# Two-layer decoder with self, cross and gated linear attention and expert layers

A Trainium2 kernel in raw Bass, and a series of changes to it. Each change is traced through the code, then its result is given.

The kernel runs a two-layer decoder over four sequences of 512 rows, in six phases with hand-written semaphores between the engines. In the first phase `u` counts 256 units, 64 per sequence `b`; `s` is the step inside a sequence, `g` the head pair and `j` the step inside the pair, and the tensor, scalar and vector engines walk the same `u` loop, each with its own order of calls. The tensor engine hands out PSUM banks 6 and 7 in turn through `take_next`, which waits for the reader recorded for the bank's previous use; scores use banks 0 to 2. The scalar engine evacuates banks and takes exponentials, and the vector engine does maxima, operand splits and layer norms, whose scratch is `mv` and `lnv`. While sequence `b` is in attention, `tail(b - 1, s)` finishes the projection, residual sum and norm of the sequence before it.

## The inputs

The reference program's inputs, by name, type and shape:

~~~text
x: float32 [4, 512, 128]
ctx_1024: float32 [4, 77, 128]
L0_attn_ln_gamma: float32 [128]
L0_attn_ln_beta: float32 [128]
L0_attn_Wq: float32 [128, 1024]
L0_attn_Wk: float32 [128, 1024]
L0_attn_Wv: float32 [128, 1024]
L0_attn_Wo: float32 [1024, 128]
L0_xattn_Wq: float32 [128, 1024]
L0_xattn_bq: float32 [1024]
L0_xattn_Wk: float32 [128, 1024]
L0_xattn_bk: float32 [1024]
L0_xattn_Wv: float32 [128, 1024]
L0_xattn_bv: float32 [1024]
L0_xattn_Wo: float32 [1024, 128]
L0_xattn_bo: float32 [128]
L0_xattn_ln_gamma: float32 [128]
L0_xattn_ln_beta: float32 [128]
L0_ffn_router_w: float32 [8, 128]
L0_ffn_w1: float32 [8, 512, 128]
L0_ffn_b1: float32 [8, 512]
L0_ffn_w2: float32 [8, 128, 512]
L0_ffn_b2: float32 [8, 128]
L1_attn_Wq: float32 [128, 1024]
L1_attn_Wk: float32 [128, 1024]
L1_attn_Wv: float32 [128, 1024]
L1_attn_Wg: float32 [128, 1024]
L1_attn_Wa: float32 [128, 16]
L1_attn_ba: float32 [16]
L1_attn_Wo: float32 [1024, 128]
L1_attn_gn_w: float32 [1024]
L1_attn_gn_b: float32 [1024]
L1_xattn_Wq: float32 [128, 512]
L1_xattn_Wk: float32 [128, 512]
L1_xattn_Wv: float32 [128, 512]
L1_xattn_Wo: float32 [512, 128]
L1_xattn_bo: float32 [128]
L1_ffn_Wr: float32 [128, 8]
L1_ffn_br: float32 [8]
L1_ffn_W1: float32 [8, 128, 256]
L1_ffn_b1: float32 [8, 256]
L1_ffn_W2: float32 [8, 256, 128]
L1_ffn_b2: float32 [8, 128]
~~~

## The kernel

This version passes the check below. Parts that the changes do not touch are left out, as marked.

~~~python
from contextlib import ExitStack
import concourse.bass as bass
from concourse import mybir
P = 128
ALU = mybir.AluOpType
ACT = mybir.ActivationFunctionType
AX = mybir.AxisListType.X
F32 = mybir.dt.float32
BF16 = mybir.dt.bfloat16
U32 = mybir.dt.uint32
F32R = mybir.dt.float32r
NB = 4
S = 512
NT = S // P
D = 128
DH = 64
C = 77
H = 16
NPAIR = H // 2
HX1 = 8
E = 8
FT0 = 4
FT1 = 2
EPS = 1e-5
UNITS = H * NT
PB, PC, PD, PE_, PF = 4, 8, 12, 16, 20
WORKS = 24
WORK = 27296
PW = H * C + P - C + 1
COLS = {}
# ... lines 31 to 35 left out
NCOLS = _n
ROWS = {"xg": (0, 128), "xb": (128, 256), "ba": (256, 272), "br": (272, 280)}
NROWS = 280
CONSTS = {"ident": (0, 128), "upto": (128, 256), "after": (256, 384), "block": (384, 512), "iota": (512, 520),
          "sel": (520, 536), "mask": (536, 1048), "heads": (1048, 1050)}
NCONSTS = 1050
def decoder(nc, T):
    with ExitStack() as ctx:
        def sb(name, shape, dt=F32):
            return ctx.enter_context(nc.sbuf_tensor(name, shape, dt))
        sems = {}
        def sem(name):
            if name not in sems:
                sems[name] = ctx.enter_context(nc.semaphore(name))
            return sems[name]
        bank = [ctx.enter_context(nc.psum_tensor(f"bank{i}", [P, S], F32)) for i in range(8)]
        x_all = sb("x_all", [P, NB * NT, D])
        xT_all = sb("xT_all", [P, NB, S])
        yT = sb("yT", [P, S])
        res = sb("res", [P, NT, D])
        OT = sb("OT", [P, NPAIR, S])
        W0 = sb("W0", [P, 8192])
# ... lines 58 to 72 left out
        with nc.sbuf_tensor("split", [P, 12 * S], F32R) as split:
            pass
        work = sb("work", [P, WORK])
        HALF = (slice(0, DH), slice(DH, P))
        def col(name, i=0):
            return cols[:, COLS[name][0] + i:COLS[name][0] + i + 1]
# ... lines 79 to 82 left out
        iota = cst[:, 512:520]
        def carve(at, n, count=1):
            return [work[:, at + i * n:at + (i + 1) * n] for i in range(count)], at + n * count
        (xn,), a = carve(12 * S, S)
        xnT = [W1[:, 4096 + i * S:4096 + (i + 1) * S] for i in range(2)]
        q1A, q2A, k1A = ([split[:, (4 * i + j) * S:(4 * i + j + 1) * S] for j in range(4)] for i in range(3))
# ... lines 89 to 127 left out
        wsel_b = [wselC[:, i * 256:(i + 1) * 256].bitcast(BF16) for i in range(2)]
        lsel_b = [lselD[:, i * 256:(i + 1) * 256].bitcast(BF16) for i in range(2)]
        spl_r = sb("spl_r", [16, S])
        spl_m = sb("spl_m", [16, S], BF16)
        def v3(ap, n):
            return ap.rearrange("p (n k) -> p n k", n=n)
        wqA, wkA, wvA, woA = (W0[:, i * 1024:(i + 1) * 1024] for i in range(4))
        wqB, wkB, wvB, woB = (W1[:, i * 1024:(i + 1) * 1024] for i in range(4))
        w1C, w2C = W0[:, 0:4096], W0[:, 4096:8192]
        wqD, wkD, wvD, wgD, woD = (W1[:, i * 1024:(i + 1) * 1024] for i in range(5))
        wqE, wkE, wvE, woE = (W0[:, i * 512:(i + 1) * 512] for i in range(4))
        w1F, w2F = W1[:, 0:2048], W1[:, 2048:4096]
        ctxT = sb("ctxT", [P, NB * C])
        def out_w(ph):
            return {0: woA, 1: woB, 3: woD, 4: woE}[ph]
        def o_slot(w, p):
            if w // NB == 3:
                s = (8 * (w % NB) + p) % 12
                return OT[:, s, :] if s < 8 else oxD[s - 8]
            return OT[:, p, :]
        CROSS = {1: dict(n="B", w0=PB, np=NPAIR, wq=wqB, wk=wkB, wv=wvB, bias=True),
                 4: dict(n="E", w0=PE_, np=HX1 // 2, wq=wqE, wk=wkE, wv=wvE, bias=False)}
        MOE = {2: dict(n="C", w0=PC, ft=FT0, w1=w1C, w2=w2C, b1="b1_0", r=0, func=ACT.Gelu),
               5: dict(n="F", w0=PF, ft=FT1, w1=w1F, w2=w2F, b1="b1_1", r=1, func=ACT.Relu)}
        TAIL = {0: (10, 15, 16, 16, 22), 1: (1, 3, 4, 5, 8), 2: (3, 5, 6, 8, 11), 3: (4, 5, 6, 6, 7),
                4: (1, 3, 4, 5, 8), 5: (3, 5, 6, 8, 11)}
        def cross_tail(tail, w0, u):
            for b in range(NB - 1):
                k = u - 4 * b - 6
                if 0 <= k < 4:
                    for s in range(2 * k, 2 * k + 2):
                        tail(w0 + b, s)
        def tail_steps(w):
            if w // NB in (1, 4) and w % NB < NB - 1:
                return (0, 2, 4, 5, 6)
            return (0, 1, 2, 2, 3) if w == PD - 1 else TAIL[min((w + 1) // NB, 5)]
        def out_pieces(w):
            return 4 if w < NB - 1 else 1
        y_ready, yT_ready, yt_ready = sem("y_ready"), sem("yT_ready"), sem("yt_ready")
        x_ready, xTp_ready, xT_ready = sem("x_ready"), sem("xTp_ready"), sem("xT_ready")
        dve_chain, act_chain, pool_chain = sem("dve_chain"), sem("act_chain"), sem("pool_chain")
        dma_in = {k: sem("dma_" + k) for k in ("x", "small", "A", "B", "C", "D", "E", "F", "out")}
        consts_ready = sem("consts_ready")
        def loaded(eng, what, n=1):
            eng.wait_ge(dma_in[what], 16 * n)
        DMA_COUNT = {"x": 4, "small": 7, "A": 4, "B": 5, "C": 2, "D": 5, "E": 4, "F": 2}
        ENDS = {0: [("a_pv", 32), ("a_o", 32)],
                1: [("B_s", 16)],
                2: [("y_ready", 12), ("C_hw", 128)],
                3: [("y_ready", 15), ("d_og", 32)],
                4: [("E_s", 16)]}
        def enter(eng, ph):
            for name, value in ENDS[ph - 1]:
                eng.wait_ge(sem(name), value)
        owner = {}
        where = {}
        def take(pe, i, reader, value):
            if i in owner:
                s, n = owner[i]
                pe.wait_ge(s, n)
            owner[i] = (reader, value)
            return bank[i]
        turn = [0]
        def take_next(pe, key, reader, value):
            i = 6 + turn[0] % 2
            turn[0] += 1
            where[key] = bank[i]
            return take(pe, i, reader, value)
        block_ctx = ctx.enter_context(nc.Block())
        @block_ctx.sync
        def _(sp):
            sp.dma_start(x_all[:, 0:4, :], T["x"][0].rearrange("(t p) d -> p t d", p=P)).then_inc(dma_in["x"], 16)
            sp.dma_start(cst[:, 0:520], T["consts"][:, 0:520]).then_inc(dma_in["small"], 16)
            sp.dma_start(work[:, 26000:26530], T["consts"][:, 520:1050]).then_inc(dma_in["small"], 16)
# ... lines 202 to 204 left out
            for b in range(1, NB):
                sp.dma_start(x_all[:, 4 * b:4 * b + 4, :], T["x"][b].rearrange("(t p) d -> p t d", p=P))\
                    .then_inc(dma_in["x"], 16)
            sp.dma_start(v3(woA, 8), T["L0_attn_Wo"].rearrange("(n p) d -> p n d", p=P)).then_inc(dma_in["A"], 16)
# ... lines 209 to 233 left out
            for b in range(NB):
                sp.wait_ge(x_ready, PF + b + 1)
                sp.dma_start(T["out"][b].rearrange("(t p) d -> p t d", p=P), x_all[:, 4 * b:4 * b + 4, :])\
                    .then_inc(dma_in["out"], 16)
            sp.wait_ge(dma_in["out"], 16 * NB)
        @block_ctx.tensor
        def _(pe):
            mm = nc.tensor.matmul
            def tail(w, s, last=False):
                ph = w // NB
                at = tail_steps(w)
                k, pieces = s - at[0], out_pieces(w)
                if 0 <= k < pieces and ph in (0, 1, 3, 4):
                    n = 4 if ph == 4 else 8
                    if k == 0:
                        pe.wait_ge(sem({0: "a_o", 1: "B_o", 3: "d_og", 4: "E_o"}[ph]), n * (w % NB + 1))
                        take_next(pe, ("y", w), yT_ready, w + 1)
                    for p in range(k * n // pieces, (k + 1) * n // pieces):
                        m = mm(where["y", w][:, :], out_w(ph)[:, p * P:(p + 1) * P], o_slot(w, p),
                               start=(p == 0), stop=(p == n - 1))
                    if k == pieces - 1:
                        m.then_inc(y_ready, 1)
                if s == at[1]:
                    pe.wait_ge(yT_ready, w + 1)
                    out = take_next(pe, ("yt", w), sem("sum_done"), w + 1)
                    for t in range(NT):
                        m = nc.tensor.transpose(out[:, t * P:(t + 1) * P], yT[:, t * P:(t + 1) * P], ident)
                    m.then_inc(yt_ready, 1)
                if s == at[4] and w < PF:
                    pe.wait_ge(x_ready, w + 1)
                    out = take_next(pe, ("xT", w), xT_ready, w + 1)
                    b = w % NB
                    for t in range(NT):
                        m = nc.tensor.transpose(out[:, t * P:(t + 1) * P], x_all[:, 4 * b + t, :], ident)
                    m.then_inc(xTp_ready, 1)
            def a_norm_T(b):
                pe.wait_ge(sem("a_xn"), b + 1)
                out = take_next(pe, ("a_xn", b), sem("a_xnT"), b + 1)
                for t in range(NT):
                    m = nc.tensor.transpose(out[:, t * P:(t + 1) * P], v3(xn, NT)[:, t, :], ident)
                m.then_inc(sem("a_xnp"), 1)
            def a_v(b, hf, t):
                n = 8 * b + 4 * hf + t
                pe.wait_ge(sem("a_xnT"), b + 1)
                out = take_next(pe, ("a_v", n), sem("a_vs"), n + 1)
                mm(out[:, :], xnT[b % 2][:, t * P:(t + 1) * P], wvA[:, hf * S:(hf + 1) * S], start=True, stop=True)\
                    .then_inc(sem("a_vp"), 1)
            def a_qk(g, w, ready, done):
                b, p = g // 8, g % 8
                pe.wait_ge(sem("a_xnT"), b + 1)
                out = take_next(pe, (ready, g), sem(done), g + 1)
                mm(out[:, :], w[:, p * P:(p + 1) * P], xnT[b % 2], start=True, stop=True).then_inc(sem(ready), 1)
            def a_scores(u):
                g, hh, t = u // 8, (u // 4) % 2, u % 4
# ... lines 288 to 293 left out
                k = k1A[i]
                mm(out[:, :], q1A[i][:, t * P:(t + 1) * P], k, start=True, stop=False)
                mm(out[:, :], q2A[i][:, t * P:(t + 1) * P], k, start=False, stop=True).then_inc(sem("a_s"), 1)
            def a_turn(u):
                pe.wait_ge(sem("a_n"), u + 1)
                out = take(pe, 3 + u % 2, sem("a_pt"), u + 1)
                for k in range(NT):
                    m = nc.tensor.transpose(out[:, k * P:(k + 1) * P], pA[u % 5][:, k * P:(k + 1) * P], ident)
                m.then_inc(sem("a_t"), 1)
            def a_out(g, k):
                b, p = g // 8, g % 8
                if k == 0:
                    pe.wait_ge(sem("a_pt"), 8 * g + 8)
                    pe.wait_ge(sem("a_vs"), 8 * b + 4 * (p // 4) + 4)
                    take(pe, 5, sem("a_o"), g + 1)
                for hh in range(2):
                    m = mm(bank[5][hh * DH:(hh + 1) * DH, :], v3(vA[p // 4], NT)[:, k, (2 * (p % 4) + hh) * DH:(2 * (p % 4) + hh + 1) * DH],
                           v3(ptA[(2 * g + hh) % 4], NT)[:, k, :], start=(k == 0), stop=(k == NT - 1))
                if k == NT - 1:
                    m.then_inc(sem("a_pv"), 1)
            loaded(pe, "small", 7)
            loaded(pe, "A", 4)
            a_norm_T(0)
            a_qk(0, wkA, "a_kp", "a_ke")
            a_qk(0, wqA, "a_qp", "a_qe")
            for t in range(NT):
                a_v(0, 0, t)
            NU = NB * UNITS
            for u in range(NU + 9):
                b, s, g, j = u // UNITS, u % UNITS, u // 8, u % 8
                if u < NU:
                    if b:
                        tail(b - 1, s)
                    if s == 24 and b + 1 < NB:
                        a_norm_T(b + 1)
                    if j == 0 and g + 1 < 32:
                        a_qk(g + 1, wkA, "a_kp", "a_ke")
                    if j == 1 and g + 1 < 32:
                        a_qk(g + 1, wqA, "a_qp", "a_qe")
                    if 48 <= s < 56 and s % 2 and b + 1 < NB:
                        a_v(b + 1, 0, (s - 48) // 2)
                    if 16 <= s < 24 and s % 2:
                        a_v(b, 1, (s - 16) // 2)
                    a_scores(u)
                if 4 <= u < NU + 4:
                    a_turn(u - 4)
                if u >= 13:
                    h, k = divmod(u - 13, 8)
                    if k < NT and h < 32:
                        a_out(h, k)
            def cross_kv(c):
                n = c["n"]
                for p in range(c["np"]):
                    out = take_next(pe, (n + "k", p), sem(n + "_ks"), p + 1)
                    mm(out[:, 0:NB * C], c["wk"][:, p * P:(p + 1) * P], ctxT[:, :], start=True, stop=True)\
                        .then_inc(sem(n + "_kp"), 1)
                nh = c["np"] * P // S
                for i in range(NB * nh):
                    b, hf = i // nh, i % nh
                    out = take_next(pe, (n + "v", i), sem(n + "_vs"), i + 1)
                    mm(out[0:C, :], ctxT[:, b * C:(b + 1) * C], c["wv"][:, hf * S:(hf + 1) * S], start=True, stop=True)\
                        .then_inc(sem(n + "_vp"), 1)
            def cross_q(c, b):
                n, np_ = c["n"], c["np"]
                pe.wait_ge(xT_ready, c["w0"] - NB + b + 1)
                for p in range(np_):
                    k = np_ * b + p
                    out = take_next(pe, (n + "q", k), sem(n + "_qs"), k + 1)
                    mm(out[:, :], c["wq"][:, p * P:(p + 1) * P], xT_all[:, b, :], start=True, stop=True)\
                        .then_inc(sem(n + "_qp"), 1)
            def cross_scores(c, b, t):
# ... lines 365 to 370 left out
                for p in range(np_):
# ... lines 372 to 374 left out
                    m = mm(out[:, (p % 3) * 2 * C:(p % 3 + 1) * 2 * C],
                           v3(qTB, NPAIR)[:, p, t * P:(t + 1) * P], kd, start=True, stop=True)
                m.then_inc(sem(n + "_s"), 1)
            def cross_turn(c, b, t):
# ... lines 379 to 389 left out
            def cross_out(c, b):
# ... lines 391 to 395 left out
                for p in range(np_):
                    k = np_ * b + p
                    out = take_next(pe, (n + "o", k), sem(n + "_o"), k + 1)
                    for hh in range(2):
                        h = 2 * p + hh
                        m = mm(out[hh * DH:(hh + 1) * DH, :], v3(vcB, NB)[:, b, h * DH:(h + 1) * DH],
                               v3(ptB, H)[:, h, :], start=True, stop=True)
                    m.then_inc(sem(n + "_pv"), 1)
            def cross(ph):
# ... lines 405 to 425 left out
            def moe_logits(m_, b):
                n, r = m_["n"], m_["r"]
                pe.wait_ge(xT_ready, m_["w0"] - NB + b + 1)
                out = take_next(pe, (n + "lg", b), sem(n + "_lg"), b + 1)
                for t in range(NT):
                    m = mm(out[:, t * E:(t + 1) * E], xT_all[:, b, t * P:(t + 1) * P], rw[:, r * E:(r + 1) * E],
                           start=True, stop=True)
                m.then_inc(sem(n + "_lgp"), 1)
            def moe_wT(m_, b):
                n = m_["n"]
                pe.wait_ge(sem(n + "_wt"), b + 1)
                out = take_next(pe, (n + "wT", b), sem(n + "_sel"), b + 1)
                for t in range(NT):
                    m = nc.tensor.transpose(out[0:E, t * P:(t + 1) * P], rt[:, 11, t, :], ident)
                m.then_inc(sem(n + "_wTp"), 1)
            def moe_h(m_, i):
                n, steps = m_["n"], E * m_["ft"]
                b, s = i // steps, i % steps
                pe.wait_ge(xT_ready, m_["w0"] - NB + b + 1)
                out = take(pe, i % 3, sem(n + "_h"), i + 1)
                mm(out[:, :], m_["w1"][:, s * P:(s + 1) * P], xT_all[:, b, :], start=True, stop=True)\
                    .then_inc(sem(n + "_hp"), 1)
# ... lines 448 to 486 left out
            def d_alpha(b):
                pe.wait_ge(xT_ready, PC + b + 1)
                out = take_next(pe, ("d_al", b), sem("d_z"), b + 1)
                for t in range(NT):
                    m = mm(out[:, t * H:(t + 1) * H], xT_all[:, b, t * P:(t + 1) * P], rw[:, 16:32], start=True, stop=True)
                m.then_inc(sem("d_al"), 1)
            def d_sums(b):
# ... lines 494 to 499 left out
                mm(out[:, 0:64], upto, spD[3], start=True, stop=True)
                mm(out[:, 64:128], after, spD[3], start=True, stop=True).then_inc(sem("d_lcp"), 1)
            def d_v(b, hf, t):
                n = 8 * b + 4 * hf + t
                out = take_next(pe, ("d_v", n), sem("d_vs"), n + 1)
                mm(out[:, :], xT_all[:, b, t * P:(t + 1) * P], wvD[:, hf * S:(hf + 1) * S], start=True, stop=True)\
                    .then_inc(sem("d_vp"), 1)
            def d_decays(g):
# ... lines 508 to 515 left out
                for hh in range(2):
                    out = take(pe, 1 - hh, sem("d_dm"), 2 * g + hh + 1)
                    mm(out[:, :], sel[:, 2 * p + hh:2 * p + hh + 1].to_broadcast([P, P]), lsel_b[b % 2],
                       start=True, stop=False)
                    mm(out[:, :], ident_b[:, :], mask[:, :], start=False, stop=True).then_inc(sem("d_la"), 1)
            def d_proj(g, i):
                b, p = g // 8, g % 8
                pe.wait_ge(xT_ready, PC + b + 1)
                reader = (sem("d_silu"), 2 * g + i + 1) if i < 2 else (sem("d_th"), g + 1)
                out = take_next(pe, ("d_p", g, i), *reader)
                mm(out[:, :], (wqD, wkD, wgD)[i][:, p * P:(p + 1) * P], xT_all[:, b, :], start=True, stop=True)\
                    .then_inc(sem("d_gp_" if i == 2 else "d_pp"), 1)
# ... lines 528 to 535 left out
            def d_kturn(g):
                pe.wait_ge(sem("d_silu"), 2 * g + 2)
                out = take(pe, 4, sem("d_kd"), g + 1)
                for c in range(NT):
                    m = nc.tensor.transpose(out[:, c * P:(c + 1) * P], kTD[g % 2][:, c * P:(c + 1) * P], ident)
                m.then_inc(sem("d_kt"), 1)
# ... lines 542 to 566 left out
            def d_mean(k, i):
                pe.wait_ge(sem("d_gs"), 2 * k + i + 1)
                out = take_next(pe, ("d_gn", 2 * k + i), sem("d_gr"), 2 * k + i + 1)
                src = gnD[0][:, 4 * (k % 2):4 * (k % 2) + 4] if i == 0 else gnD[2][:, 0:4]
                mm(out[:, 0:4], block, src, start=True, stop=True).then_inc(sem("d_gp"), 1)
            def phase_d():
                loaded(pe, "D", DMA_COUNT["D"])
# ... lines 574 to 621 left out
        def _(act):
            A = nc.scalar.activation
            chain = [0]
            def link(ins):
                chain[0] += 1
                ins.then_inc(act_chain, 1)
                act.wait_ge(act_chain, chain[0])
            def tail(w, s):
                ph, b = w // NB, w % NB
                at = tail_steps(w)
                if s == at[0] + out_pieces(w) - 1:
                    act.wait_ge(y_ready, w + 1)
                    if w:
                        act.wait_ge(yt_ready, w)
                    src = bank[5] if ph in (2, 5) else where["y", w]
                    if ph in (1, 4):
                        A(yT[:, :], src[:, :], ACT.Identity, bias=col("bo0" if ph == 1 else "bo1")).then_inc(yT_ready, 1)
                    else:
                        A(yT[:, :], src[:, :], ACT.Copy).then_inc(yT_ready, 1)
                if s == at[4] and w < PF:
                    act.wait_ge(xTp_ready, w + 1)
                    A(xT_all[:, b, :], where["xT", w][:, :], ACT.Copy).then_inc(xT_ready, 1)
            def a_norm_T(b):
                act.wait_ge(sem("a_xnp"), b + 1)
                if b >= 2:
                    act.wait_ge(sem("a_kp"), 8 * (b - 1))
                    act.wait_ge(sem("a_vp"), 8 * (b - 1))
                A(xnT[b % 2], where["a_xn", b][:, :], ACT.Identity, bias=col("ln_b"), scale=col("ln_g"))\
                    .then_inc(sem("a_xnT"), 1)
            def a_v(b, hf, t):
                n = 8 * b + 4 * hf + t
                act.wait_ge(sem("a_vp"), n + 1)
                if b and t == 0:
                    act.wait_ge(sem("a_pv"), 8 * b - 8 + 4 * hf + 4)
                A(v3(vA[hf], NT)[:, t, :], where["a_v", n][:, :], ACT.Copy).then_inc(sem("a_vs"), 1)
            def a_evac(g, proj, dst, free, done, scale):
                act.wait_ge(sem(proj), g + 1)
                if g:
                    act.wait_ge(sem(free), g)
                A(dst, where[proj, g][:, :], ACT.Copy, scale=scale).then_inc(sem(done), 1)
            def a_k(g):
                a_evac(g, "a_kp", ktA, "a_ks", "a_ke", 1.0)
            def a_q(g):
                if g:
                    act.wait_ge(sem("a_qd"), g)
                a_evac(g, "a_qp", qtA, "a_qs", "a_qe", 0.125)
            def a_qdup(g, hh):
                act.wait_ge(sem("a_qe"), g + 1)
                if g >= 2:
                    act.wait_ge(sem("a_s"), 8 * (g - 1))
                m = A(q2A[2 * (g % 2) + hh][HALF[1 - hh], :], qtA[HALF[hh], :], ACT.Copy)
                if hh:
                    m.then_inc(sem("a_qd"), 1)
            def a_exp(u):
                act.wait_ge(sem("a_mx"), u + 1)
                if u >= 5:
                    act.wait_ge(sem("a_t"), u - 4)
                A(pA[u % 5], bank[u % 3][:, :], ACT.Exp, bias=nmax[:, u % 8:u % 8 + 1],
                  accum_out=rsum[0][:, u % 8:u % 8 + 1]).then_inc(sem("a_e"), 1)
            def a_pt(u):
                h = u // 4
                act.wait_ge(sem("a_t"), u + 1)
                if u >= 16 and u % 8 == 0:
                    act.wait_ge(sem("a_pv"), u // 8 - 1)
                A(v3(ptA[h % 4], NT)[:, :, (u % 4) * P:(u % 4 + 1) * P], v3(bank[3 + u % 2][:, :], NT), ACT.Copy)\
                    .then_inc(sem("a_pt"), 1)
            loaded(act, "small", 7)
            a_norm_T(0)
            a_k(0)
            a_q(0)
            a_qdup(0, 0)
            a_qdup(0, 1)
            for t in range(NT):
                a_v(0, 0, t)
            NU = NB * UNITS
            for u in range(NU + 4):
                b, s, g, j = u // UNITS, u % UNITS, u // 8, u % 8
                if u < NU:
                    if b:
                        tail(b - 1, s)
                    if s == 24 and b + 1 < NB:
                        a_norm_T(b + 1)
                    if 48 <= s < 56 and s % 2 and b + 1 < NB:
                        a_v(b + 1, 0, (s - 48) // 2)
                    if 16 <= s < 24 and s % 2:
                        a_v(b, 1, (s - 16) // 2)
                    a_exp(u)
                    if g + 1 < 32:
                        if j == 0:
                            a_k(g + 1)
                        if j == 1:
                            a_q(g + 1)
                        if j in (3, 4):
                            a_qdup(g + 1, j - 3)
                if u >= 4:
                    a_pt(u - 4)
            def cross_v(c):
                n = c["n"]
                nh = c["np"] * P // S
                act.wait_ge(sem(n + "_zero"), 2)
                for i in range(NB * nh):
                    act.wait_ge(sem(n + "_vp"), i + 1)
                    b, hf = i // nh, i % nh
                    A(v3(vcB, NB)[0:C, b, hf * S:(hf + 1) * S], where[n + "v", i][0:C, :], ACT.Copy)\
                        .then_inc(sem(n + "_vs"), 1)
            def cross_q(c, b):
# ... lines 728 to 730 left out
                for p in range(np_):
                    k = np_ * b + p
                    act.wait_ge(sem(n + "_qp"), k + 1)
                    src = where[n + "q", k][:, :]
                    if c["bias"]:
                        i = A(v3(qTB, NPAIR)[:, p, :], src, ACT.Identity, bias=col("bq", p))
                    else:
                        i = A(v3(qTB, NPAIR)[:, p, :], src, ACT.Copy)
                    i.then_inc(sem(n + "_qs"), 1)
            def cross_exp(c, b, t):
                n = c["n"]
                u = NT * b + t
                hs = 2 * c["np"]
                act.wait_ge(sem(n + "_sub"), u + 1)
                p = pB[u % 3][:, 0:hs * C]
                A(p, p, ACT.Exp, scale=0.125).then_inc(sem(n + "_e"), 1)
# ... lines 747 to 778 left out
            def moe_exp(m_, b):
                n = m_["n"]
                act.wait_ge(sem(n + "_d"), b + 1)
                if n == "C":
                    A(lnv[:, 4, :], lnv[:, 3, :], ACT.Exp).then_inc(sem(n + "_e"), 1)
                else:
                    A(rt[:, 2, :, :], rt[:, 1, :, :], ACT.Exp).then_inc(sem(n + "_e"), 1)
# ... lines 786 to 800 left out
            def d_softplus(b):
                act.wait_ge(sem("d_az"), b + 1)
                link(A(spD[2], spD[1], ACT.Exp, scale=-1.0))
                A(spD[2], spD[2], ACT.Ln, bias=1.0).then_inc(sem("d_ln"), 1)
            def d_kdec(b):
                act.wait_ge(sem("d_lcs"), b + 1)
                if b >= 2:
                    act.wait_ge(sem("d_kd"), 8 * (b - 1))
                A(kdecD[b % 2], lcD[b % 2][:, 64:128], ACT.Exp, scale=-1.0).then_inc(sem("d_kdec"), 1)
            def d_v(b, hf, t):
                n = 8 * b + 4 * hf + t
                act.wait_ge(sem("d_vp"), n + 1)
                if b and t == 0:
                    act.wait_ge(sem("d_pv"), 8 * b - 8 + 4 * hf + 4)
                A(v3(vD[hf], NT)[:, t, :], where["d_v", n][:, :], ACT.Copy).then_inc(sem("d_vs"), 1)
# ... lines 816 to 833 left out
            def d_tanh(g, i):
                src = where["d_p", g, i][:, :]
                if i < 2:
                    act.wait_ge(sem("d_pp"), 2 * g + i + 1)
                    if g:
                        act.wait_ge(sem("d_silu"), 2 * g - 1 + i)
                    A(tqD[i], src, ACT.Tanh, scale=0.5).then_inc(sem("d_tq"), 1)
                else:
                    act.wait_ge(sem("d_gp_"), g + 1)
                    if g >= 8:
                        act.wait_ge(sem("d_og"), g - 7)
                    A(thD[g % 8], src, ACT.Tanh, scale=0.5).then_inc(sem("d_th"), 1)
            def d_o(g):
                act.wait_ge(sem("d_pv"), g + 1)
                act.wait_ge(sem("d_bs"), g + 1)
                if g >= 12:
                    act.wait_ge(y_ready, PD + (g - 12) // 8 + 1)
                elif g == 0:
                    act.wait_ge(y_ready, PB + 4)
                A(o_slot(PD + g // 8, g % 8), bank[5][:, :], ACT.Copy).then_inc(sem("d_o"), 1)
# ... lines 854 to 887 left out
            phase_d()
            cross(4)
            moe(5)
            for s in range(32):
                tail(WORKS - 1, s)
        @block_ctx.vector
        def _(dve):
            V = nc.vector
            chain = [0]
            def link(ins):
                chain[0] += 1
                ins.then_inc(dve_chain, 1)
                dve.wait_ge(dve_chain, chain[0])
            def ln_stats(src):
                for t in range(NT):
                    i = V.bn_stats(bn[:, t, :], src[:, t, :])
                link(i)
                for t in range(NT):
                    i = V.bn_aggr(mv[:, t, :], bn[:, t, :])
                link(i)
                link(V.tensor_scalar(lnv[:, 0, :], mv[:, :, 1], EPS, None, ALU.add))
            def rsqrt(var, tmp, y):
                link(V.tensor_scalar(tmp.bitcast(U32), var.bitcast(U32), 1, None, ALU.logical_shift_right))
                link(V.tensor_scalar(y.bitcast(U32), tmp.bitcast(U32), -1.0, 1597463007.0, ALU.mult, ALU.add))
                for _ in range(4):
                    link(V.tensor_tensor(tmp, y, y, ALU.mult))
                    link(V.scalar_tensor_tensor(out=tmp, in0=tmp, scalar=-0.5, in1=var, op0=ALU.mult, op1=ALU.mult))
                    link(V.scalar_tensor_tensor(out=y, in0=tmp, scalar=1.5, in1=y, op0=ALU.add, op1=ALU.mult))
            def ln_apply(src, dst):
                rsqrt(lnv[:, 0, :], lnv[:, 2, :], lnv[:, 1, :])
                for t in range(NT):
                    i = V.tensor_scalar(dst[:, t, :], src[:, t, :], mv[:, t, 0:1], lnv[:, 1, t:t + 1],
                                        ALU.subtract, ALU.mult)
                return i
            def tail(w, s):
                ph, b = w // NB, w % NB
                at = tail_steps(w)
                x = x_all[:, 4 * b:4 * b + 4, :]
                if s == at[1]:
                    dve.wait_ge(yt_ready, w + 1)
                    V.tensor_tensor(res[:, :, :], x, v3(where["yt", w][:, :], NT), ALU.add).then_inc(sem("sum_done"), 1)
                    dve.wait_ge(sem("sum_done"), w + 1)
                    ln_stats(res)
                if ph == 1:
                    if s == at[2]:
                        link(ln_apply(res, res))
                        g, bb = (rows[:, ROWS[k][0]:ROWS[k][1]].unsqueeze(1).to_broadcast([P, NT, D]) for k in ("xg", "xb"))
                        link(V.tensor_tensor(res[:, :, :], res[:, :, :], g, ALU.mult))
                        link(V.tensor_tensor(res[:, :, :], res[:, :, :], bb, ALU.add))
                        link(V.tensor_tensor(res[:, :, :], res[:, :, :], x, ALU.add))
                        ln_stats(res)
                    if s == at[3]:
                        ln_apply(res, x).then_inc(x_ready, 1)
                elif s == at[2]:
                    ln_apply(res, x).then_inc(x_ready, 1)
            def split_rows(src, n, dst):
                link(V.tensor_copy(dst[0:n, :], src))
                link(V.tensor_tensor(spl_r[0:n, :], src, dst[0:n, :], ALU.subtract))
                link(V.tensor_copy(spl_m[0:n, :], spl_r[0:n, :]))
                V.tensor_copy(dst[32:32 + n, :], spl_m[0:n, :])
                return V.tensor_tensor(dst[64:64 + n, :], spl_r[0:n, :], spl_m[0:n, :], ALU.subtract)
            def a_split(g, step):
                for hh in range(2):
                    i, own, other = 2 * (g % 2) + hh, HALF[hh], HALF[1 - hh]
                    if step == 1:
                        if hh == 0:
                            dve.wait_ge(sem("a_ke"), g + 1)
                            if g >= 2:
                                dve.wait_ge(sem("a_s"), 8 * (g - 1))
                        m = V.tensor_copy(k1A[i][own, :], ktA[own, :])
                    if step == 2:
                        m = V.tensor_tensor(k1A[i][other, :], ktA[own, :], k1A[i][own, :].bitcast(F32), ALU.subtract)
                    if step == 3:
                        if hh == 0:
                            dve.wait_ge(sem("a_qe"), g + 1)
                        m = V.tensor_copy(q1A[i][own, :], qtA[own, :])
                    if step == 4 + hh:
                        m = V.tensor_tensor(q2A[i][own, :], qtA[own, :], q1A[i][own, :].bitcast(F32), ALU.subtract)
                    if step == 6:
                        m = V.tensor_copy(q1A[i][other, :], q2A[i][own, :].bitcast(F32))
                if step == 2:
                    m.then_inc(sem("a_ks"), 1)
                elif step == 6:
                    m.then_inc(sem("a_qs"), 1)
                elif step != 4:
                    link(m)
            def a_max(u):
                dve.wait_ge(sem("a_s"), u + 1)
                if u >= 8:
                    dve.wait_ge(sem("a_e"), u - 7)
                V.tensor_reduce(nmax[:, u % 8:u % 8 + 1], bank[u % 3][:, :], AX, ALU.max, negate=True)\
                    .then_inc(sem("a_mx"), 1)
            def a_norm(u):
                r = slice(u % 8, u % 8 + 1)
                dve.wait_ge(sem("a_e"), u + 1)
                if u >= 8:
                    dve.wait_ge(sem("a_n"), u - 7)
                V.reciprocal(rsum[1][:, r], rsum[0][:, r]).then_inc(sem("a_r"), 1)
            def a_o(g):
                b = g // 8
                dve.wait_ge(sem("a_pv"), g + 1)
                if b and g % 8 == 0:
                    dve.wait_ge(y_ready, b)
                V.tensor_copy(OT[:, g % 8, :], bank[5][:, :]).then_inc(sem("a_o"), 1)
            loaded(dve, "small", 7)
            V.tensor_copy(ident_b[:, :], ident)
            V.tensor_copy(sel[:, :], work[:, 26000:26016])
            V.tensor_copy(heads[:, :], work[:, 26528:26530])
            V.tensor_copy(mask[:, :], work[:, 26016:26528]).then_inc(consts_ready, 1)
            loaded(dve, "x", 4)
            ln_stats(x_all[:, 0:4, :])
            ln_apply(x_all[:, 0:4, :], v3(xn, NT)).then_inc(sem("a_xn"), 1)
            for step in range(1, 7):
                a_split(0, step)
            NU = NB * UNITS
            for u in range(NU + 1):
                b, s, g, j = u // UNITS, u % UNITS, u // 8, u % 8
                if u < NU:
                    if b:
                        tail(b - 1, s)
                    if b + 1 < NB and s == 22:
                        ln_stats(x_all[:, 4 * b + 4:4 * b + 8, :])
                    if b + 1 < NB and s == 23:
                        dve.wait_ge(sem("a_xnp"), b + 1)
                        ln_apply(x_all[:, 4 * b + 4:4 * b + 8, :], v3(xn, NT)).then_inc(sem("a_xn"), 1)
                    a_max(u)
                if 1 <= u < NU + 1:
                    a_norm(u - 1)
                if 1 <= j <= 6 and g + 1 < 32:
                    a_split(g + 1, j)
                if j == 1 and g >= 2:
                    a_o(g - 2)
            a_o(30)
            a_o(31)
            def cross_k(c):
                n = c["n"]
                dve.wait_ge(sem(n + "_zero"), 1)
                kd = kdB.rearrange("p (q b h c) -> p q b h c", q=NPAIR, b=NB, h=2)
                for p in range(c["np"]):
                    dve.wait_ge(sem(n + "_kp"), p + 1)
                    src = where[n + "k", p]
                    for hh in range(2):
                        r = slice(hh * DH, (hh + 1) * DH)
                        s_ = src[r, 0:NB * C].rearrange("p (b c) -> p b c", b=NB)
                        if c["bias"]:
                            i = V.tensor_scalar(kd[r, p, :, hh, :], s_, col("bk", p)[r, :], None, ALU.add)
                        else:
                            i = V.tensor_copy(kd[r, p, :, hh, :], s_)
                    i.then_inc(sem(n + "_ks"), 1)
            def cross_sub(c, b, t):
                n, np_ = c["n"], c["np"]
                u = NT * b + t
                dve.wait_ge(sem(n + "_s"), u + 1)
                m = statB[u % 2]
                parts = [(q, min(3, np_ - 3 * q)) for q in range((np_ + 2) // 3)]
                for q, k in parts:
# ... lines 1044 to 1062 left out
            def cross_o(c, b):
# ... lines 1064 to 1066 left out
                for p in range(np_):
                    k = np_ * b + p
                    dve.wait_ge(sem(n + "_pv"), k + 1)
                    src = where[n + "o", k][:, :]
                    if c["bias"]:
                        i = V.tensor_scalar(OT[:, p, :], src, col("bv", p), None, ALU.add)
                    else:
                        i = V.tensor_copy(OT[:, p, :], src)
                    i.then_inc(sem(n + "_o"), 1)
            def cross(ph):
# ... lines 1077 to 1094 left out
            def bc(ap):
                return ap.to_broadcast([P, 4, 8])
            def moe_route1(m_, b):
                n = m_["n"]
                dve.wait_ge(sem(n + "_lgp"), b + 1)
                lg = rt[:, 0, :, :]
                src = v3(where[n + "lg", b][:, 0:4 * E], 4)
                if n == "C":
                    V.tensor_copy(lg, src).then_inc(sem(n + "_lg"), 1)
                    dve.wait_ge(sem(n + "_lg"), b + 1)
                    for t in range(NT):
# ... lines 1106 to 1112 left out
                else:
                    br = rows[:, ROWS["br"][0]:ROWS["br"][1]].unsqueeze(1).to_broadcast([P, 4, 8])
                    V.tensor_tensor(lg, src, br, ALU.add).then_inc(sem(n + "_lg"), 1)
                    dve.wait_ge(sem(n + "_lg"), b + 1)
                    link(V.tensor_reduce(rt[:, 3, :, 0], lg, AX, ALU.max))
# ... lines 1118 to 1147 left out
            def moe_route3(m_, b):
                n = m_["n"]
                dve.wait_ge(sem(n + "_wTp"), b + 1)
                src = where[n + "wT", b][0:E, :]
                V.tensor_copy(wT_C[0:E, (b % 2) * S:(b % 2 + 1) * S], src)
                if n == "C":
                    dve.wait_ge(sem("C_zero"), 1)
                split_rows(src, E, wsel_b[b % 2]).then_inc(sem(n + "_sel"), 1)
            def moe(ph):
                m_ = MOE[ph]
# ... lines 1158 to 1182 left out
            def d_z(b):
                dve.wait_ge(sem("d_al"), b + 1)
                ba = rows[:, ROWS["ba"][0]:ROWS["ba"][1]].unsqueeze(1).to_broadcast([P, NT, H])
                V.tensor_tensor(v3(spD[0], NT), v3(where["d_al", b][:, 0:64], NT), ba, ALU.add).then_inc(sem("d_z"), 1)
                dve.wait_ge(sem("d_z"), b + 1)
                link(V.tensor_scalar(spD[1], spD[0], -1.0, None, ALU.mult))
                V.tensor_tensor(spD[1], spD[1], spD[0], ALU.max).then_inc(sem("d_az"), 1)
            def d_sp(b):
                dve.wait_ge(sem("d_ln"), b + 1)
                V.scalar_tensor_tensor(out=spD[3], in0=spD[0], scalar=0.0, in1=spD[2], op0=ALU.max, op1=ALU.add)\
                    .then_inc(sem("d_sp"), 1)
            def d_lsel(b):
                dve.wait_ge(sem("d_LT"), b + 1)
                split_rows(where["d_LT", b][0:H, :], H, lsel_b[b % 2]).then_inc(sem("d_lsel"), 1)
                dve.wait_ge(sem("d_lcp"), b + 1)
                V.tensor_copy(lcD[b % 2], where["d_lc", b][:, 0:128]).then_inc(sem("d_lcs"), 1)
# ... lines 1199 to 1268 left out
            def d_gate(k):
# ... lines 1270 to 1276 left out
                A_, B_ = gnD[6][:, 12:16], gnD[5][:, 8:12]
# ... lines 1278 to 1329 left out
        def _(pool):
            G = nc.gpsimd
            chain = [0]
            def link(ins):
                chain[0] += 1
                ins.then_inc(pool_chain, 1)
                pool.wait_ge(pool_chain, chain[0])
# ... lines 1337 to 1382 left out
def kernel(**inputs):
# ... lines 1384 to 1386 left out
    I = {k: np.asarray(v) for k, v in inputs.items()}
    def by_partition(v, n):
        return v.reshape(n, P).T
# ... lines 1390 to 1412 left out
    c[:, 536:1048] = np.tile((i[:, None] > i[None, :]) * 1e30, (1, NT))
# ... lines 1414 to 1416 left out
    T = {}
    feed = {}
    for k, a in arrays.items():
        a = np.ascontiguousarray(a)
        feed[f"in_{k}"] = a
        T[k] = nc.dram_tensor(f"in_{k}", a.shape, mybir.dt.from_np(a.dtype), kind="ExternalInput").ap()
    T["out"] = nc.dram_tensor("out_0", (NB, S, D), F32, kind="ExternalOutput").ap()
# ... lines 1424 to 1427 left out
~~~

## The check

Each version is built for the chip and then run in the instruction-level simulator with its race detector on. The run must end, and the outputs must be finite and agree with the reference within bounds. A version can fail by a data race (a PSUM bank conflict among them), a semaphore race, a deadlock, NaN or inf, wrong values, a read of memory that it has not written, or a refusal by the build. The simulator fills memory that was never written with NaN and refuses most reads of bytes that still belong to an earlier tile.

## Change 1, to the kernel above

~~~diff
--- before.py
+++ after.py
@@ -324,7 +324,7 @@
                 if u < NU:
                     if b:
                         tail(b - 1, s)
-                    if s == 24 and b + 1 < NB:
+                    if s == 26 and b + 1 < NB:
                         a_norm_T(b + 1)
                     if j == 0 and g + 1 < 32:
                         a_qk(g + 1, wkA, "a_kp", "a_ke")
~~~

The tensor engine's loop now reaches `a_norm_T(b + 1)` at `s == 26` instead of `s == 24`, while the other engines keep their order. Two things are to be checked: whether `xn` is held unchanged until the later transposes raise `a_xnp`, and whether the bank that `take_next` hands to `a_norm_T` is released by work the scalar engine issues before its own wait on `a_xnp`.

The vector engine writes `xn` at `s == 23`, after `dve.wait_ge(sem("a_xnp"), b + 1)`. For `b` 0 this raises `a_xn` to 2. The next write, at `u` 87, waits for `a_xnp` 2, which the last transpose of `a_norm_T(1)` raises, so `xn` stays unchanged until then.

`take_next` alternates two banks, so each call meets the owner left two calls earlier. Before `a_norm_T(1)` at `u` 26 come the key `a_qk` of pair 4 at `u` 24 and its query `a_qk` at `u` 25. The bank's recorded reader is therefore `a_ke`, value 5. The scalar engine raises that in `a_k(4)` at `u` 24, but in that step `a_norm_T(b + 1)` and `a_exp(u)` come first.

The scalar queue, strict FIFO by the Trainium skill's PSUM page, stops at `u` 24 on `a_xnp` 2 with `a_ke` at 4. `a_xnp` 2 needs the transposes, the transposes need `a_ke` 5, and `a_ke` 5 is queued behind the stopped wait. `a_exp(24)` is held too, so the vector engine's `a_norm(24)` never sees `a_e` 25.

Verdict: it deadlocks.

Result: the version deadlocked.

~~~text
DeadlockException: Deadlock detected!
simulate(): machine quiescent with 30 timeline(s) still parked — deadlock:
  core 0 I-11876: parked on SemWait { wait: SyncWait { sync_type: semaphore, id: 131, ant_name: Some("a_e"), wait_mode: sem_ge_imm, wait_value: Some(25), wait_reg: None }, receive_overhead_ns: 11 }
  core 0 I-18633: parked on SemWait { wait: SyncWait { sync_type: semaphore, id: 230, ant_name: Some("a_r"), wait_mode: sem_ge_imm, wait_value: Some(25), wait_reg: None }, receive_overhead_ns: 35 }
  core 0 I-18635: parked on DeviceAcquire { device: Engine { engine: Pool, component: WAIT_STAGE }, role: OTHER, parts: DeviceParts { mask: 65535, mode: 0 } }
  core 0 I-18637: parked on DeviceAcquire { device: Engine { engine: Pool, component: WAIT_STAGE }, role: OTHER, parts: DeviceParts { mask: 65535, mode: 0 } }
[cut]
~~~

## Change 2, to the kernel above

~~~diff
--- before.py
+++ after.py
@@ -149,7 +149,7 @@
                  4: dict(n="E", w0=PE_, np=HX1 // 2, wq=wqE, wk=wkE, wv=wvE, bias=False)}
         MOE = {2: dict(n="C", w0=PC, ft=FT0, w1=w1C, w2=w2C, b1="b1_0", r=0, func=ACT.Gelu),
                5: dict(n="F", w0=PF, ft=FT1, w1=w1F, w2=w2F, b1="b1_1", r=1, func=ACT.Relu)}
-        TAIL = {0: (10, 15, 16, 16, 22), 1: (1, 3, 4, 5, 8), 2: (3, 5, 6, 8, 11), 3: (4, 5, 6, 6, 7),
+        TAIL = {0: (10, 14, 17, 17, 22), 1: (1, 3, 4, 5, 8), 2: (3, 5, 6, 8, 11), 3: (4, 5, 6, 6, 7),
                 4: (1, 3, 4, 5, 8), 5: (3, 5, 6, 8, 11)}
         def cross_tail(tail, w0, u):
             for b in range(NB - 1):
@@ -324,7 +324,7 @@
                 if u < NU:
                     if b:
                         tail(b - 1, s)
-                    if s == 24 and b + 1 < NB:
+                    if s == 26 and b + 1 < NB:
                         a_norm_T(b + 1)
                     if j == 0 and g + 1 < 32:
                         a_qk(g + 1, wkA, "a_kp", "a_ke")
@@ -699,7 +699,7 @@
                 if u < NU:
                     if b:
                         tail(b - 1, s)
-                    if s == 24 and b + 1 < NB:
+                    if s == 26 and b + 1 < NB:
                         a_norm_T(b + 1)
                     if 48 <= s < 56 and s % 2 and b + 1 < NB:
                         a_v(b + 1, 0, (s - 48) // 2)
@@ -909,12 +909,15 @@
             def rsqrt(var, tmp, y):
                 link(V.tensor_scalar(tmp.bitcast(U32), var.bitcast(U32), 1, None, ALU.logical_shift_right))
                 link(V.tensor_scalar(y.bitcast(U32), tmp.bitcast(U32), -1.0, 1597463007.0, ALU.mult, ALU.add))
-                for _ in range(4):
+                for _ in range(3):
                     link(V.tensor_tensor(tmp, y, y, ALU.mult))
                     link(V.scalar_tensor_tensor(out=tmp, in0=tmp, scalar=-0.5, in1=var, op0=ALU.mult, op1=ALU.mult))
                     link(V.scalar_tensor_tensor(out=y, in0=tmp, scalar=1.5, in1=y, op0=ALU.add, op1=ALU.mult))
-            def ln_apply(src, dst):
+            def ln_rstd():
                 rsqrt(lnv[:, 0, :], lnv[:, 2, :], lnv[:, 1, :])
+            def ln_apply(src, dst, rstd=True):
+                if rstd:
+                    ln_rstd()
                 for t in range(NT):
                     i = V.tensor_scalar(dst[:, t, :], src[:, t, :], mv[:, t, 0:1], lnv[:, 1, t:t + 1],
                                         ALU.subtract, ALU.mult)
@@ -926,9 +929,18 @@
                 if s == at[1]:
                     dve.wait_ge(yt_ready, w + 1)
                     V.tensor_tensor(res[:, :, :], x, v3(where["yt", w][:, :], NT), ALU.add).then_inc(sem("sum_done"), 1)
-                    dve.wait_ge(sem("sum_done"), w + 1)
-                    ln_stats(res)
-                if ph == 1:
+                    if w >= NB - 1:
+                        dve.wait_ge(sem("sum_done"), w + 1)
+                        ln_stats(res)
+                if w < NB - 1:
+                    if s == at[1] + 1:
+                        dve.wait_ge(sem("sum_done"), w + 1)
+                        ln_stats(res)
+                    if s == at[1] + 2:
+                        ln_rstd()
+                    if s == at[2]:
+                        ln_apply(res, x, rstd=False).then_inc(x_ready, 1)
+                elif ph == 1:
                     if s == at[2]:
                         link(ln_apply(res, res))
                         g, bb = (rows[:, ROWS[k][0]:ROWS[k][1]].unsqueeze(1).to_broadcast([P, NT, D]) for k in ("xg", "xb"))
@@ -1002,21 +1014,24 @@
             NU = NB * UNITS
             for u in range(NU + 1):
                 b, s, g, j = u // UNITS, u % UNITS, u // 8, u % 8
+                if u >= 1:
+                    a_norm(u - 1)
+                if u < NU:
+                    a_max(u)
+                if j == 1 and g >= 2:
+                    a_o(g - 2)
+                if 1 <= j <= 6 and g + 1 < 32:
+                    a_split(g + 1, j)
                 if u < NU:
                     if b:
                         tail(b - 1, s)
                     if b + 1 < NB and s == 22:
                         ln_stats(x_all[:, 4 * b + 4:4 * b + 8, :])
                     if b + 1 < NB and s == 23:
+                        ln_rstd()
+                    if b + 1 < NB and s == 24:
                         dve.wait_ge(sem("a_xnp"), b + 1)
-                        ln_apply(x_all[:, 4 * b + 4:4 * b + 8, :], v3(xn, NT)).then_inc(sem("a_xn"), 1)
-                    a_max(u)
-                if 1 <= u < NU + 1:
-                    a_norm(u - 1)
-                if 1 <= j <= 6 and g + 1 < 32:
-                    a_split(g + 1, j)
-                if j == 1 and g >= 2:
-                    a_o(g - 2)
+                        ln_apply(x_all[:, 4 * b + 4:4 * b + 8, :], v3(xn, NT), rstd=False).then_inc(sem("a_xn"), 1)
             a_o(30)
             a_o(31)
             def cross_k(c):
~~~

The change shifts tail steps and both `a_norm_T` calls, drops one `rsqrt` iteration, splits layer norm across loop steps and reorders the vector loop. Two things are to be checked: whether `mv` and `lnv` hold one normalization's values from `ln_stats` through `ln_rstd` to `ln_apply`, and whether every wait in the reordered loops, `a_xn` and `a_xnp` included, depends only on work that can already issue.

`TAIL[0]` serves `w` 0 to 2. Their tails add at step 14, run `ln_stats(res)` at 15, `ln_rstd()` at 16 and `ln_apply(res, x, rstd=False)` at 17. The next sequence's norm uses steps 22, 23 and 24, so the two never interleave on `mv` and `lnv`. Each group of writes to `mv` and `lnv` ends in a `link` before it is read; a semaphore is one of the remedies that the Trainium skill's VectorE page gives for a stale same-engine read after write. Three Newton steps on a seed within 4 percent reach fp32.

At `u` 24 the vector engine needs `a_e` 24 from scalar step 23, `a_s` 25 from tensor step 24 and `a_xnp` 1, then raises `a_xn` to 2. The tensor engine asks for it at step 26. Two `take_next` calls back stands the key `a_qk` of step 24, so the bank needs `a_ke` `8 * b + 5`, raised by scalar step 24 ahead of the scalar wait at 26.

`a_o(g - 2)` needs `a_pv` `g - 1`, raised at tensor step `8 * g`, one step earlier. `y_ready` at 13 precedes the sum at 14, and `x_ready` at 17 precedes the transposes at 22.

Verdict: it passes the check.

Result: the version passed the check.

## Change 3, on top of change 2

~~~diff
--- before.py
+++ after.py
@@ -699,7 +699,7 @@
                 if u < NU:
                     if b:
                         tail(b - 1, s)
-                    if s == 26 and b + 1 < NB:
+                    if s == 24 and b + 1 < NB:
                         a_norm_T(b + 1)
                     if 48 <= s < 56 and s % 2 and b + 1 < NB:
                         a_v(b + 1, 0, (s - 48) // 2)
~~~

The scalar engine's `a_norm_T(b + 1)` returns to `s == 24`, while the tensor engine's stays at `s == 26`. Two things are to be checked: whether every bank release that the tensor engine needs before raising `a_xnp` precedes the scalar engine's wait at `s == 24`, and whether the vector engine can raise `a_xn` at `s == 24` without scalar work queued behind that wait.

On the scalar engine, step `u` 24 issues `a_norm_T(1)`, then `a_exp(24)`, then `a_k(4)`, the call that raises `a_ke` to 5. The tensor engine reaches its own `a_norm_T(1)` at `u` 26. Since `take_next` alternates banks 6 and 7, the bank it gets was last taken two calls earlier, by the key `a_qk` of pair 4 at `u` 24, with `a_ke` and value 5 recorded in `owner`. The release stands behind the scalar wait, not before it.

The vector engine at `u` 24 runs `a_norm(23)` on `a_e` 24 and `a_max(24)` on `a_s` 25, which `a_scores(24)` raises two tensor steps before `a_norm_T(1)`. Its wait for `a_xnp` 1 was met by `a_norm_T(0)`. It raises `a_xn` to 2 without any scalar work from behind the wait.

The circle is between two engines. The scalar engine holds at `a_xnp` 2 with `a_ke` at 4; the tensor engine holds at `a_ke` 5 before the transposes that raise `a_xnp`. With `a_exp(24)` unissued, the vector engine stops at `u` 25, where `a_norm(24)` waits for `a_e` 25.

Verdict: it deadlocks.

Result: the version deadlocked.

~~~text
DeadlockException: Deadlock detected!
simulate(): machine quiescent with 30 timeline(s) still parked — deadlock:
  core 0 I-11861: parked on SemWait { wait: SyncWait { sync_type: semaphore, id: 131, ant_name: Some("a_e"), wait_mode: sem_ge_imm, wait_value: Some(25), wait_reg: None }, receive_overhead_ns: 11 }
  core 0 I-18393: parked on SemWait { wait: SyncWait { sync_type: semaphore, id: 230, ant_name: Some("a_r"), wait_mode: sem_ge_imm, wait_value: Some(25), wait_reg: None }, receive_overhead_ns: 35 }
  core 0 I-18395: parked on DeviceAcquire { device: Engine { engine: Pool, component: WAIT_STAGE }, role: OTHER, parts: DeviceParts { mask: 65535, mode: 0 } }
  core 0 I-18397: parked on DeviceAcquire { device: Engine { engine: Pool, component: WAIT_STAGE }, role: OTHER, parts: DeviceParts { mask: 65535, mode: 0 } }
[cut]
~~~

## Change 4, on top of change 2

~~~diff
--- before.py
+++ after.py
@@ -149,7 +149,7 @@
                  4: dict(n="E", w0=PE_, np=HX1 // 2, wq=wqE, wk=wkE, wv=wvE, bias=False)}
         MOE = {2: dict(n="C", w0=PC, ft=FT0, w1=w1C, w2=w2C, b1="b1_0", r=0, func=ACT.Gelu),
                5: dict(n="F", w0=PF, ft=FT1, w1=w1F, w2=w2F, b1="b1_1", r=1, func=ACT.Relu)}
-        TAIL = {0: (10, 14, 17, 17, 22), 1: (1, 3, 4, 5, 8), 2: (3, 5, 6, 8, 11), 3: (4, 5, 6, 6, 7),
+        TAIL = {0: (10, 15, 16, 16, 22), 1: (1, 3, 4, 5, 8), 2: (3, 5, 6, 8, 11), 3: (4, 5, 6, 6, 7),
                 4: (1, 3, 4, 5, 8), 5: (3, 5, 6, 8, 11)}
         def cross_tail(tail, w0, u):
             for b in range(NB - 1):
~~~

The first `TAIL` entry goes from `(10, 14, 17, 17, 22)` to `(10, 15, 16, 16, 22)`, moving the sum and the final `ln_apply` of the early tails. Two things are to be checked: whether `ln_apply` with `rstd=False` reads an `lnv[:, 1, :]` that `ln_rstd` computed from that tail's `ln_stats`, and whether `mv` and `lnv` are free when `ln_stats` runs at `s == 22`.

The tail of `w` 0 to 2 runs while sequence `w + 1` is in attention, now with `at[1]` 15 and `at[2]` 16. The test `s == at[1] + 1` puts `ln_stats(res)` at step 16 and `s == at[1] + 2` puts `ln_rstd()` at step 17. The test `s == at[2]` is also met at step 16. There `ln_stats(res)` renews `mv` and `lnv[:, 0, :]`, and `ln_apply(res, x, rstd=False)` follows at once, reading `lnv[:, 1, t:t + 1]`. The last writer of that slice was `ln_rstd()` at step 23 of the sequence before, for the input rows of sequence `w + 1`.

At `s == 22` the tail's `ln_apply` and its `ln_rstd` of step 17 are already ahead on the vector queue. Step 23 renews `lnv[:, 1, :]` before the `ln_apply` of step 24, so the input norm is right.

The tail thus subtracts the right mean but scales by another sequence's deviation: sequence 1 is scaled with rows of sequence 2. No wait is missing, so the wrong `x_all` of sequences 0 to 2 flows through every later phase into the output.

Verdict: it gives wrong values.

Result: the version gave wrong values.

~~~text
output 0 (4, 512, 128): relative error 1.362e-01 (under 2e-2 is asked for); farthest at (1, 91, 12): 1.0396119356155396 for -2.297959804534912
~~~

## Change 5, on top of change 2

~~~diff
--- before.py
+++ after.py
@@ -149,7 +149,7 @@
                  4: dict(n="E", w0=PE_, np=HX1 // 2, wq=wqE, wk=wkE, wv=wvE, bias=False)}
         MOE = {2: dict(n="C", w0=PC, ft=FT0, w1=w1C, w2=w2C, b1="b1_0", r=0, func=ACT.Gelu),
                5: dict(n="F", w0=PF, ft=FT1, w1=w1F, w2=w2F, b1="b1_1", r=1, func=ACT.Relu)}
-        TAIL = {0: (10, 14, 17, 17, 22), 1: (1, 3, 4, 5, 8), 2: (3, 5, 6, 8, 11), 3: (4, 5, 6, 6, 7),
+        TAIL = {0: (10, 15, 16, 16, 22), 1: (1, 3, 4, 5, 8), 2: (3, 5, 6, 8, 11), 3: (4, 5, 6, 6, 7),
                 4: (1, 3, 4, 5, 8), 5: (3, 5, 6, 8, 11)}
         def cross_tail(tail, w0, u):
             for b in range(NB - 1):
@@ -324,7 +324,7 @@
                 if u < NU:
                     if b:
                         tail(b - 1, s)
-                    if s == 26 and b + 1 < NB:
+                    if s == 24 and b + 1 < NB:
                         a_norm_T(b + 1)
                     if j == 0 and g + 1 < 32:
                         a_qk(g + 1, wkA, "a_kp", "a_ke")
@@ -699,7 +699,7 @@
                 if u < NU:
                     if b:
                         tail(b - 1, s)
-                    if s == 26 and b + 1 < NB:
+                    if s == 24 and b + 1 < NB:
                         a_norm_T(b + 1)
                     if 48 <= s < 56 and s % 2 and b + 1 < NB:
                         a_v(b + 1, 0, (s - 48) // 2)
@@ -909,7 +909,7 @@
             def rsqrt(var, tmp, y):
                 link(V.tensor_scalar(tmp.bitcast(U32), var.bitcast(U32), 1, None, ALU.logical_shift_right))
                 link(V.tensor_scalar(y.bitcast(U32), tmp.bitcast(U32), -1.0, 1597463007.0, ALU.mult, ALU.add))
-                for _ in range(3):
+                for _ in range(4):
                     link(V.tensor_tensor(tmp, y, y, ALU.mult))
                     link(V.scalar_tensor_tensor(out=tmp, in0=tmp, scalar=-0.5, in1=var, op0=ALU.mult, op1=ALU.mult))
                     link(V.scalar_tensor_tensor(out=y, in0=tmp, scalar=1.5, in1=y, op0=ALU.add, op1=ALU.mult))
@@ -1018,7 +1018,7 @@
                     a_norm(u - 1)
                 if u < NU:
                     a_max(u)
-                if j == 1 and g >= 2:
+                if j == 0 and g >= 2:
                     a_o(g - 2)
                 if 1 <= j <= 6 and g + 1 < 32:
                     a_split(g + 1, j)
~~~

The change restores the earlier `TAIL[0]`, both `a_norm_T` calls at `s == 24` and four `rsqrt` iterations, and moves `a_o` to `j == 0`. Two things are to be checked: whether the vector engine can raise `a_xn` before needing the `a_s` that `a_scores` raises after `a_norm_T`, and whether each early tail's `ln_rstd` precedes the `ln_apply` that uses its `lnv`.

At `u` 24 the vector loop issues `a_norm(23)`, then `a_max(24)`, and only after them the `ln_apply` that raises `a_xn` to 2. `a_max(24)` waits for `a_s` 25; the scores of units 0 to 23 have brought it to 24. On the tensor engine the same step opens with `a_norm_T(1)`, whose first line `pe.wait_ge(sem("a_xn"), b + 1)` asks for 2; `a_scores(24)` comes after it.

So `a_s` 25 waits behind `a_xn` 2 on the tensor engine, and `a_xn` 2 waits behind `a_s` 25 on the vector engine. The scalar engine joins them at its own step 24, waiting for `a_xnp` 2 from the transposes that never start.

At the second place, the tails of `w` 0 to 2 run `ln_apply` at step 16 and `ln_rstd()` at step 17, so they would read a stale `lnv[:, 1, :]`. A further fault is that `j == 0` also holds at `u` 256, where `a_o(30)` would issue a second time and lift `a_o` to 33. The earliest of these steps is `u` 80, past the stop at `u` 24.

Verdict: it deadlocks.

Result: the version deadlocked.

~~~text
DeadlockException: Deadlock detected!
simulate(): machine quiescent with 18 timeline(s) still parked — deadlock:
  core 0 I-11865: parked on SemWait { wait: SyncWait { sync_type: semaphore, id: 132, ant_name: Some("a_s"), wait_mode: sem_ge_imm, wait_value: Some(25), wait_reg: None }, receive_overhead_ns: 11 }
  core 0 I-18635: parked on SemWait { wait: SyncWait { sync_type: semaphore, id: 230, ant_name: Some("a_r"), wait_mode: sem_ge_imm, wait_value: Some(25), wait_reg: None }, receive_overhead_ns: 35 }
  core 0 I-18637: parked on DeviceAcquire { device: Engine { engine: Pool, component: WAIT_STAGE }, role: OTHER, parts: DeviceParts { mask: 65535, mode: 0 } }
  core 0 I-18639: parked on DeviceAcquire { device: Engine { engine: Pool, component: WAIT_STAGE }, role: OTHER, parts: DeviceParts { mask: 65535, mode: 0 } }
[cut]
~~~
